# A change to a kernel

A Trainium2 kernel in raw Bass. Each change is traced through the code before it is run; then its result is given, and at the end why.

## The inputs

From the reference program:

~~~python
kernel_name = 'mk_adaln_attn_ffn_d1_seqx_r4_4112a3'
~~~

The reference program's inputs, by name, type and shape:

~~~text
x: float32 [8, 256, 512]
cond_2048: float32 [8, 512]
L0_cond_Wq: float32 [256, 256]
L0_cond_Wk: float32 [256, 256]
L0_cond_Wv: float32 [256, 256]
L0_cond_b: float32 [1]
L0_attn_Wq: float32 [512, 512]
L0_attn_Wk: float32 [512, 512]
L0_attn_Wv: float32 [512, 512]
L0_attn_Wo: float32 [512, 512]
L0_cond2_W_ih: float32 [512, 1536]
L0_cond2_W_hh: float32 [512, 1536]
L0_cond2_b_ih: float32 [1536]
L0_cond2_b_hh: float32 [1536]
L0_ffn_gate_w: float32 [8, 512]
L0_ffn_gate_b: float32 [8]
L0_ffn_bias: float32 [8]
L0_ffn_w1: float32 [8, 352, 512]
L0_ffn_b1: float32 [8, 352]
L0_ffn_w2: float32 [8, 512, 352]
L0_ffn_b2: float32 [8, 512]
~~~

## The kernel

This version passes the check below. Parts that the changes do not touch are left out, as marked.

~~~python
from contextlib import ExitStack
import concourse.bass as bass
from concourse import mybir
F32 = mybir.dt.float32
F16 = mybir.dt.float16
BF16 = mybir.dt.bfloat16
I32 = mybir.dt.int32
ALU = mybir.AluOpType
ACT = mybir.ActivationFunctionType
AX = mybir.AxisListType
P = 128
B, S, D = 8, 256, 512
KD = D // P
# ... lines 14 to 22 left out
NQ = G3 // P
NE, HF = 8, 352
TOK = B * S
FC = (HF + P - 1) // P
HL = HF - (FC - 1) * P
SPT = 32
TT = SPT * B
NT = S // SPT
HFP = FC * P
EH = NE // 2
C_ID = 0
C_DESC8 = C_ID + P
C_ALL = C_DESC8 + NE
# ... lines 36 to 46 left out
def program(nc, ins, out):
    ctx = ExitStack()
    with ctx:
        def sb(stack, name, shape, dt=F32):
            return stack.enter_context(nc.sbuf_tensor(name, shape, dt))
        def sem(stack, name):
            return stack.enter_context(nc.semaphore(name))
        ps = ctx.enter_context(nc.psum_tensor("ps", [P, 8, 512], F32))
        cst = sb(ctx, "cst", [P, C_ALL])
        x1T = sb(ctx, "x1T", [P, KD, S, B])
        ident = cst[:, C_ID:C_ID + P]
        att = ExitStack()
        with att:
            hT = sb(att, "hT", [P, KD, B, S])
            first_attention_uniform_and_general(nc, ins, ps, cst, ident, x1T, hT, sb, sem)
            second_attention(nc, ins, ps, cst, ident, x1T, hT, sb, sem)
        gru_and_ffn(nc, ins, out, ps, cst, ident, x1T, sb, sem)
def first_attention_uniform_and_general(nc, ins, ps, cst, ident, x1T, hT, sb, sem):
    st = ExitStack()
    with st:
# ... lines 67 to 71 left out
        top = sb(st, "top", [B, 1])
# ... lines 73 to 102 left out
        with nc.Block() as block:
            @block.sync
            def _(sp):
                sp.dma_start(mask[:, :], ins["cond"]).then_inc(d_mask, 16)
                sp.dma_start(b0[:, :], ins["cond_b"]).then_inc(d_mask, 16)
                sp.dma_start(cst[:, :], ins["consts"]).then_inc(d_cst, 16)
# ... lines 109 to 113 left out
                sp.dma_start(wv[:, :, :], ins["cond_WvT"].rearrange("(k p) o -> p k o", p=P)).then_inc(d_wv, 16)
                sp.dma_start(x1T[:, :, :, :].rearrange("p k s b -> p k (s b)"),
                             ins["xT"].rearrange("(k p) n -> p k n", p=P)).then_inc(d_xT, 16)
# ... lines 117 to 122 left out
            def _(dve):
                n = [0]
                def step(ins_):
                    n[0] += 1
                    ins_.then_inc(v_step, 1)
                    dve.wait_ge(v_step, n[0])
# ... lines 129 to 140 left out
                nc.vector.scalar_tensor_tensor(out=bias[:, :], in0=mask[:, :], scalar=bz[:, 0:1],
                                               in1=pen[:, :], op0=ALU.mult, op1=ALU.add).then_inc(v_rows, 1)
# ... lines 143 to 158 left out
            def _(pe):
# ... lines 160 to 166 left out
                for b in range(B):
                    bank = b % 4
# ... lines 169 to 309 left out
def second_attention(nc, ins, ps, cst, ident, x1T, hT, sb, sem):
    st = ExitStack()
    with st:
# ... lines 313 to 323 left out
        tmp = sb(st, "tmp", [P, KD, S])
# ... lines 325 to 355 left out
        v_d = sem(st, "v_d")
# ... lines 357 to 368 left out
        with nc.Block() as block:
            @block.sync
            def _(sp):
                sp.dma_start(tab[:, :], ins["table"]).then_inc(d_tab, 16)
                for t, name in ((wq, "attn_WqT"), (wk, "attn_WkT"), (wv, "attn_WvT"), (wo, "attn_WoT")):
                    sp.dma_start(t[:, :, :], ins[name].rearrange("(k p) o -> p k o", p=P)).then_inc(d_w, 16)
# ... lines 375 to 381 left out
            def _(pe):
# ... lines 383 to 387 left out
                def scores(b, r, h):
                    n = b * (2 * NH) + r * NH + h
                    bank = h % 4
# ... lines 391 to 412 left out
                with pe.Fori(0, B) as b:
# ... lines 414 to 436 left out
                    for h in range(NH + 1):
                        if h < NH:
                            scores(b, 0, h)
                        if h >= 1:
                            g = h - 1
                            pe.wait_ge(v_d, b * NH + g + 1)
# ... lines 443 to 452 left out
                    for h in range(NH + 2):
# ... lines 454 to 456 left out
                        if 0 <= g < NH:
# ... lines 458 to 464 left out
                            bank = 4 + g % 2
# ... lines 466 to 492 left out
            def _(act):
                def exps(b, r, h):
# ... lines 495 to 506 left out
                    bank = h % 4
# ... lines 508 to 547 left out
            def _(dve):
# ... lines 549 to 558 left out
                def maxima(b, r, h):
                    n = b * (2 * NH) + r * NH + h
                    dve.wait_ge(p_s, n + 2)
                    bank = h % 4
# ... lines 563 to 570 left out
                with dve.Fori(0, B) as b:
# ... lines 572 to 586 left out
                    for h in range(NH + 1):
                        if h < NH:
                            maxima(b, 0, h)
                        if h >= 1:
                            g = h - 1
                            recip(b, 0, g)
                            nc.vector.tensor_copy(rdiag[:, g, :, g], rl[:, 0, g, :]).then_inc(v_d, 1)
                    dve.wait_ge(p_c, (b + 1) * NH)
                    c = [0]
                    def step(i_):
                        c[0] += 1
                        i_.then_inc(v_k, 1)
                        dve.drain()
# ... lines 600 to 639 left out
                            nc.vector.tensor_scalar(En[:, g % 2, P:P + S], E[:, g % 2, P:P + S], rl[:, 1, g, 1:2],
                                                    None, ALU.mult).then_inc(v_n, 1)
                    for m in range(KD):
                        dve.wait_ge(p_o, b * KD + m + 1)
                        xv = x1T[:, m, :, bass.ds(b, 1)].rearrange("p s a -> p (s a)")
                        nc.vector.tensor_tensor(xv, ps[:, m, 0:S], xv, ALU.add).then_inc(v_x, 1)
K_STEPS = 2 + 2 * (HEAVY // 8) + 5 * (HEAVY % 8)
# ... lines 647 to 653 stand in the diff
DOWN_AT = [[max(REST_AT[i] + 1, DOWN_FIRST + (2 * i + half) * (DOWN_LAST - DOWN_FIRST + 1) // (2 * NCH))
            for half in range(2)] for i in range(NCH)]
BCAST_AT = [GATE_AT[e * FC] - 2 for e in range(NE)]
B2_AT = 5
TB = max(sum(ACT_AT[j] <= REST_AT[i] for j in range(i, NCH)) for i in range(NCH))
RING = max(sum(CAST_AT[j] <= DOWN_AT[i][1] for j in range(i, NCH)) for i in range(NCH))
assert all(UP_AT[i] > ACT_AT[i - 2] - 1 for i in range(2, NCH))
assert all(CAST_AT[i] > DOWN_AT[i - RING][1] for i in range(RING, NCH))
assert all(ACT_AT[i] > REST_AT[i - TB] for i in range(TB, NCH))
assert all(BCAST_AT[e] > BCAST_AT[e - 1] + 1 for e in range(1, NE)) and BCAST_AT[0] >= 4
assert all(BCAST_AT[e] + 1 > GATE_AT[(e - 1) * FC - 1] for e in range(2, NE))
assert DOWN_AT[NCH - 1][1] < SPT - 2
R_STEPS = 17
def gru_and_ffn(nc, ins, out, ps, cst, ident, x1T, sb, sem):
    top = ExitStack()
    with top:
        whf = sb(top, "whf", [P, KD, G3])
        w1f = sb(top, "w1f", [P, KD, 2, EH * HFP])
        w2f = sb(top, "w2f", [P, FC, 2, EH * D])
        gi = sb(top, "gi", [P, NQ, SPT, B])
        h32 = sb(top, "h32", [P, KD, B])
        hp = sb(top, "hp", [P, KD, 2, B], F16)
        gwp = sb(top, "gwp", [P, KD, 2, NE], F16)
        b1 = sb(top, "b1", [P, FC, NE])
# ... lines 678 to 693 stand in the diff
        stage = sb(st, "stage", [P, 4, TT])
        tmp = sb(st, "wtmp", [P, EH * D])
        bgi = sb(st, "bgi", [P, 2, NQ])
# ... lines 697 to 706 stand in the diff
        d_g = [sem(st, f"q_gi{j}") for j in range(4)]
        v_z = sem(st, "q_zero")
        v_b = sem(st, "q_bias")
        v_a = sem(st, "q_v")
        p_a = sem(st, "q_p")
        p_i = sem(st, "q_pi")
        a_i = sem(st, "q_ai")
        with nc.Block() as block:
            @block.sync
            def _(sp):
                sp.dma_start(wi[:, :, :], ins["W_ih"].rearrange("(k p) n -> p k n", p=P)).then_inc(d_i, 16)
                sp.dma_start(bgi[:, 0, :], ins["b_ih"]).then_inc(d_s, 16)
                sp.dma_start(bgi[:, 1, :], ins["b_hh"]).then_inc(d_s, 16)
                sp.dma_start(h32[:, :, :], ins["condT"].rearrange("(k p) b -> p k b", p=P)).then_inc(d_s, 16)
                sp.dma_start(gw[:, :, :], ins["gate_wT"].rearrange("(k p) e -> p k e", p=P)).then_inc(d_s, 16)
# ... lines 722 to 727 stand in the diff
                    sp.dma_start(b1[0:rows, c, :], ins["b1T"][c * P:c * P + rows]).then_inc(d_s, 16)
                sp.dma_start(whf[:, :, :], ins["W_hh"].rearrange("(k p) n -> p k n", p=P)).then_inc(d_w, 16)
                for k in range(KD):
                    sp.dma_start(w1f[:, k, :, :].rearrange("p a (e h) -> p (a e) h", h=HFP)[:, :, 0:HF],
                                 ins["w1T"][k * P:(k + 1) * P, :].rearrange("p (e h) -> p e h", h=HF)).then_inc(d_w, 16)
                for c in range(FC):
                    rows = P if c < FC - 1 else HL
                    sp.dma_start(w2f[0:rows, c, :, :].rearrange("p a n -> p (a n)"),
                                 ins["w2T"][c * P:c * P + rows].rearrange("p e d -> p (e d)")).then_inc(d_w, 16)
                with sp.Fori(0, NT) as t:
                    for q in range(NQ):
                        sp.wait_ge(a_i, t * NQ + q + 2)
                        sp.dma_start(gi_d[:, q, bass.ds(t * SPT, SPT), :].rearrange("p s b -> p (s b)"),
                                     stage[:, q % 4, :]).then_inc(d_g[q % 4], 16)
                for j in range(4):
                    sp.wait_ge(d_g[j], 16 * NT * NQ // 4 + 16)
            @block.tensor
            def _(pe):
                pe.wait_ge(d_i, 16)
                pe.wait_ge(v_a, 9)
                for i in range(6):
                    last = nc.tensor.transpose(ps[0:1, 6 + i // 3, (i % 3) * P:(i % 3 + 1) * P], mxa[:, i:i + 1], ident)
# ... lines 750 to 752 left out
                with pe.Fori(0, NT) as t:
                    for q in range(NQ):
                        if q < 4:
                            pe.wait_ge(a_i, t * NQ + 1)
                        else:
                            pe.wait_ge(a_i, t * NQ + q - 2)
# ... lines 759 to 765 left out
            def _(act):
                act.wait_ge(v_b, 1)
                act.nop().then_inc(a_i, 1)
                with act.Fori(0, NT) as t:
                    for q in range(NQ):
                        act.wait_ge(d_g[q % 4], t * (16 * NQ // 4) + 16 * (q // 4) + 16)
                        act.wait_ge(p_i, t * NQ + q + 1)
# ... lines 773 to 775 left out
            def _(pool):
                for j in range(4):
                    pool.nop().then_inc(d_g[j], 16)
                nc.gpsimd.memset(w1f[:, :, :, :].rearrange("p k a (e h) -> p (k a e) h", h=HFP)[:, :, HF:HFP], 0.0)\
                    .then_inc(v_z, 1)
                pool.wait_ge(v_z, 1)
                nc.gpsimd.memset(w2f[HL:P, FC - 1, :, :], 0.0).then_inc(v_z, 1)
                pool.wait_ge(v_z, 2)
                nc.gpsimd.memset(b1[:, :, :], 0.0).then_inc(v_z, 1)
            @block.vector
            def _(dve):
                n = [0]
                def step(i_):
                    n[0] += 1
                    i_.then_inc(v_a, 1)
                    dve.wait_ge(v_a, n[0])
# ... lines 792 to 807 stand in the diff
                    big(mx[:, O_WHH, k:k + 1], whf[:, k, :])
                    big(mx[:, O_W1, k:k + 1], w1f[:, k, :, :])
                for c in range(FC):
                    last = big(mx[:, O_W2, c:c + 1], w2f[:, c, :, :])
                step(last)
                step(nc.vector.tensor_reduce(mxa[:, :], mx[:, :, :], AX.X, ALU.max))
# ... lines 814 to 823 left out
                step(nc.vector.tensor_scalar(sc[:, 0:6], ps[:, 6, 0:6], 1e-6, None, ALU.max))
                def pow2(i, j):
                    step(nc.vector.tensor_scalar(sc[:, i:j].bitcast(I32), sc[:, i:j].bitcast(I32), 0x7F800000, None,
                                                 ALU.bitwise_and))
                def times(o, a, b, f=1.0):
                    step(nc.vector.tensor_scalar(sc[:, o:o + 1], sc[:, a:a + 1], sc[:, b:b + 1], f, ALU.mult, ALU.mult))
                def inverse(o, a, f=1.0):
                    step(nc.vector.reciprocal(sc[:, o:o + 1], sc[:, a:a + 1]))
                    if f != 1.0:
                        step(nc.vector.tensor_scalar(sc[:, o:o + 1], sc[:, o:o + 1], f, None, ALU.mult))
# ... lines 834 to 839 stand in the diff
                pow2(S_U, S_U + 1)
                step(nc.vector.reciprocal(sc[:, S_U:S_U + 1], sc[:, S_U:S_U + 1]))
                step(nc.vector.tensor_scalar(sc[:, S_U:S_U + 1], sc[:, S_U:S_U + 1], 2.0 ** 14, None, ALU.mult))
                times(S_T, S_WHH, S_H)
                inverse(S_UNG, S_T)
                times(S_UN1I, S_W1, S_H)
                inverse(S_UN1, S_UN1I)
                times(S_CB, S_U, S_UN1)
                times(S_UN2I, S_W2, S_U)
                inverse(S_UN2, S_UN2I)
                times(S_T, S_GW, S_H)
                inverse(S_UNR, S_T)
                def split(f32, s, width):
                    t = tmp[:, 0:width]
                    half = f32.bitcast(F16)
                    step(nc.vector.tensor_scalar(t, f32, sc[:, s:s + 1], None, ALU.mult))
                    step(nc.vector.tensor_copy(half[:, 0:width], t))
                    step(nc.vector.tensor_tensor(half[:, width:2 * width], t, half[:, 0:width], ALU.subtract))
                for k in range(KD):
                    split(whf[:, k, :], S_WHH, G3)
                for k in range(KD):
                    for a in range(2):
                        split(w1f[:, k, a, :], S_W1, EH * HFP)
# ... lines 863 to 868 stand in the diff
                step(nc.vector.tensor_scalar(gw[:, :, :], gw[:, :, :], sc[:, S_GW:S_GW + 1], None, ALU.mult))
                step(nc.vector.tensor_copy(gwp[:, :, 0, :], gw[:, :, :]))
                step(nc.vector.tensor_tensor(gwp[:, :, 1, :], gw[:, :, :], gwp[:, :, 0, :], ALU.subtract))
# ... lines 872 to 878 stand in the diff
    st = ExitStack()
    with st:
        s1 = sb(st, "s1", [P, 2, KD, B])
        rz = sb(st, "rz", [P, 2, KD, B])
        cn = sb(st, "cn", [P, KD, B])
# ... lines 884 to 890 stand in the diff
        m1 = sb(st, "m1", [P, 2])
        m2 = sb(st, "m2", [P, 2])
        o1 = sb(st, "o1", [P, 2, NE])
        o2 = sb(st, "o2", [P, 2, NE])
        cd = sb(st, "cd", [P, 2, NE])
        cm = sb(st, "cm", [P, 2])
# ... lines 897 to 900 left out
        cb = sb(st, "cb", [P, 2, TT])
        sg = sb(st, "sg", [P, 2, TT])
        tb = sb(st, "tb", [P, TB, TT])
        hh = sb(st, "hh", [P, RING, 2, TT], F16)
        d_g = [sem(st, "d_g0"), sem(st, "d_g1")]
        p_r = sem(st, "p_r")
        p_n = sem(st, "p_n")
        p_z = sem(st, "p_z")
        v_sr = sem(st, "v_sr")
# ... lines 910 to 918 stand in the diff
        v_cur = sem(st, "v_cur")
        p_sc = sem(st, "p_sc")
        v_rt = sem(st, "v_rt")
        a_g = sem(st, "a_g")
        p_ct = sem(st, "p_ct")
        v_ct = sem(st, "v_ct")
        p_bc = sem(st, "p_bc")
        a_cb = sem(st, "a_cb")
        p_up = sem(st, "p_up")
        a_sg = sem(st, "a_sg")
        v_t = sem(st, "v_t")
        v_u = sem(st, "v_u")
        a_h = sem(st, "a_h")
        g_l = sem(st, "g_l")
        p_dn = sem(st, "p_dn")
        v_y = sem(st, "v_y")
        d_o = sem(st, "d_o")
        def ready(eng, s, count):
            eng.wait_ge(s, count + 1)
        def start(eng, *sems):
            for s in sems:
                eng.nop().then_inc(s, 1)
        with nc.Block() as block:
            @block.sync
            def _(sp):
                def load(t, half):
                    s0 = half * (SPT // 2)
                    sp.dma_start(gi[:, :, s0:s0 + SPT // 2, :].rearrange("p q s b -> p q (s b)"),
                                 gi_d[:, :, bass.ds(t * SPT + s0, SPT // 2), :].rearrange("p q s b -> p q (s b)"))\
                        .then_inc(d_g[half], 16)
# ... lines 949 to 965 left out
                sp.wait_ge(d_o, 16 * NT)
            @block.tensor
            def _(pe):
# ... lines 969 to 997 left out
                def ffn_slice(f, s):
                    if s == 0:
                        ready(pe, v_cur, f + 1)
                        ready(pe, a_cb, f * NE)
                        for g in range(2):
                            for k in range(KD):
                                for hq in range(2):
                                    last = nc.tensor.matmul(
                                        ps[:, 3, g * 2 * NE:(g + 1) * 2 * NE],
                                        cur[:, k, hq, g * P // B:(g + 1) * P // B, :].rearrange("p s b -> p (s b)"),
                                        gwp[:, k, :, :].rearrange("p a e -> p (a e)"),
                                        start=(k == 0 and hq == 0 and g == 0), stop=(k == KD - 1 and hq == 1),
                                        skip_group_check=True)
                        last.then_inc(p_sc, 1)
                    if s == 3:
                        ready(pe, v_rt, (f + 1) * R_STEPS)
                        for g in range(2):
                            last = nc.tensor.transpose(ps[0:NE, 3, g * P:(g + 1) * P], comb[:, g, :], ident)
                        last.then_inc(p_ct, 1)
                    if B2_AT <= s < B2_AT + KD:
                        second_biases(f, s - B2_AT)
                    for e in range(NE):
                        if BCAST_AT[e] == s:
                            if e == 0:
                                ready(pe, v_ct, f + 1)
                            ready(pe, a_cb, f * NE + e)
                            nc.tensor.matmul(ps[:, 3, 0:TT], ident[0:NE, e:e + 1].broadcast_to((NE, P)),
                                             combT[:, :], start=True, stop=True).then_inc(p_bc, 1)
                    for i in range(NCH):
                        if UP_AT[i] == s:
                            up(f, i)
                        for half in range(2):
                            if DOWN_AT[i][half] == s:
# ... lines 1031 to 1042 stand in the diff
                    products(0, 0).then_inc(p_r, 1)
                    products(1, 2).then_inc(p_n, 1)
                    products(2, 1).then_inc(p_z, 1)
                def tile(t, recur, ffn):
                    for s in range(SPT):
                        if recur:
                            step(t * SPT + s)
                        if ffn:
                            ffn_slice(t - 1, s)
                start(pe, p_r, p_n, p_z, p_sc, p_ct, p_bc, p_up, p_dn)
                tile(0, True, False)
                with pe.Fori(1, NT) as t:
                    tile(t, True, True)
# ... lines 1056 to 1071 stand in the diff
                    nc.scalar.activation(nxt[:, :, :, s, :].rearrange("p k a b -> p (k a) b"),
# ... lines 1073 to 1079 stand in the diff
                    for i in range(NCH):
                        e, c = i // FC, i % FC
                        if ACT_AT[i] == s:
                            ready(act, p_up, f * NCH + i + 1)
                            ready(act, v_t, f * NCH + max(i - 1, 0))
                            nc.scalar.activation(sg[:, i % 2, :], ps[:, 6 + i % 2, 0:TT], ACT.Sigmoid,
                                                 bias=b1[:, c, e:e + 1],
                                                 scale=sc[:, S_UN1:S_UN1 + 1]).then_inc(a_sg, 1)
                    for e in range(NE):
                        if BCAST_AT[e] + 1 == s:
                            ready(act, p_bc, f * NE + e + 1)
                            ready(act, v_u, f * NCH + max((e - 1) * FC, 0))
                            nc.scalar.activation(cb[:, e % 2, :], ps[:, 3, 0:TT], ACT.Copy,
                                                 scale=sc[:, S_CB:S_CB + 1]).then_inc(a_cb, 1)
                    for i in range(NCH):
                        if CAST_AT[i] == s:
                            ready(act, v_u, f * NCH + i + 1)
                            ready(act, p_dn, f * NCH + max(i - RING + 1, 0))
                            nc.scalar.activation(hh[:, i % RING, 0, :], tb[:, i % TB, :], ACT.Copy).then_inc(a_h, 1)
# ... lines 1099 to 1107 stand in the diff
                with act.Fori(1, NT) as t:
                    tile(t, True, True)
# ... lines 1110 to 1140 stand in the diff
                    return ps[:, bank, 0:KD * 2 * B].rearrange("p (g a b) -> p g a b", a=2, b=B)
                un_g = sc[:, S_UNG:S_UNG + 1]
                def add_scaled(o, products_, addend, done):
                    nc.vector.scalar_tensor_tensor(out=o, in0=products_, scalar=un_g, in1=addend,
                                                   op0=ALU.mult, op1=ALU.add).then_inc(done, 1)
                def step(n, s):
                    ready(dve, p_r, n + 1)
                    add_scaled(s1[:, 0, :, :], of_bank(0)[:, :, 0, :], gi[:, 0:KD, s, :], v_sr)
                    ready(dve, v_sr, n * 2 + 1)
                    add_scaled(s1[:, 0, :, :], of_bank(0)[:, :, 1, :], s1[:, 0, :, :], v_sr)
                    ready(dve, a_r, n + 1)
                    ready(dve, p_n, n + 1)
# ... lines 1153 to 1179 stand in the diff
                bc = lambda x: x.unsqueeze(2).broadcast_to((P, 2, NE))
                desc = cst[:, C_DESC8:C_DESC8 + NE].unsqueeze(1).broadcast_to((P, 2, NE))
                def choose(f, s):
                    c = [{0: 0, 1: 7, 2: 14}[s]]
                    def link(i_):
                        c[0] += 1
                        i_.then_inc(v_rt, 1)
                        ready(dve, v_rt, f * R_STEPS + c[0])
                    sp = ps[:, 3, 0:4 * NE].rearrange("p (g a e) -> p g a e", g=2, a=2)
                    un = sc[:, S_UNR:S_UNR + 1]
                    tt = nc.vector.tensor_tensor
                    if s == 0:
                        ready(dve, p_sc, f + 1)
                        link(nc.vector.scalar_tensor_tensor(out=scr[:, :, :], in0=sp[:, :, 0, :], scalar=un,
                                                            in1=gb[:, :].unsqueeze(1).broadcast_to((P, 2, NE)),
                                                            op0=ALU.mult, op1=ALU.add))
                        link(nc.vector.scalar_tensor_tensor(out=scr[:, :, :], in0=sp[:, :, 1, :], scalar=un,
                                                            in1=scr[:, :, :], op0=ALU.mult, op1=ALU.add))
# ... lines 1198 to 1202 left out
                    if s == 1:
                        link(nc.vector.scalar_tensor_tensor(out=scr[:, :, :], in0=o1[:, :, :], scalar=-3e38,
                                                            in1=scr[:, :, :], op0=ALU.mult, op1=ALU.add))
# ... lines 1206 to 1210 left out
                        link(tt(dg[:, :], m1[:, :], m2[:, :], ALU.subtract))
                    if s == 2:
# ... lines 1213 to 1215 left out
                        link(tt(comb[:, :, :], o1[:, :, :], o2[:, :, :], ALU.add))
                def ffn_slice(f, s):
                    if s < 3:
                        choose(f, s)
                    if s == 3:
                        ready(dve, p_ct, f + 1)
# ... lines 1222 to 1238 stand in the diff
                        for m in range(2 * (s - SPT + 2), 2 * (s - SPT + 2) + 2):
                            xr = x1T[:, m, bass.ds(f * SPT, SPT), :].rearrange("p s b -> p (s b)")
                            nc.vector.scalar_tensor_tensor(out=xr, in0=ps[:, 4 + m // 2, (m % 2) * TT:(m % 2 + 1) * TT],
                                                           scalar=sc[:, S_UN2:S_UN2 + 1], in1=xr,
                                                           op0=ALU.mult, op1=ALU.add).then_inc(v_y, 1)
                def tile(t, recur, ffn):
                    for s in range(SPT):
                        if recur:
                            if s % (SPT // 2) == 0:
                                dve.wait_ge(d_g[s // (SPT // 2)], t * 16 + 16)
                            step(t * SPT + s, s)
                        if ffn:
                            ffn_slice(t - 1, s)
                    if recur:
                        ready(dve, a_ar, t * SPT + SPT)
                        if ffn:
                            ready(dve, p_up, t * NCH)
# ... lines 1256 to 1262 stand in the diff
                tile(NT, False, True)
def constants():
    import numpy as np
    i = np.arange(P)
    own = np.concatenate([np.eye(P, dtype=np.float32),
                          np.broadcast_to(np.arange(NE, 0, -1, dtype=np.float32), (P, NE))], axis=1)
# ... lines 1269 to 1287 left out
def kernel(x, cond_2048, L0_cond_Wq, L0_cond_Wk, L0_cond_Wv, L0_cond_b, L0_attn_Wq, L0_attn_Wk, L0_attn_Wv,
# ... lines 1289 to 1294 left out
    heads = [n(w).reshape(NH, DH1, KS, P).transpose(0, 3, 2, 1) for w in (L0_cond_Wq, L0_cond_Wk, L0_cond_Wv)]
    own, table = constants()
    arrays = {
# ... lines 1298 to 1300 left out
        "xT": n(x).transpose(2, 1, 0).reshape(D, S * B),
        "cond": n(cond_2048),
        "condT": n(cond_2048).T,
        "cond_b": np.broadcast_to(n(L0_cond_b).reshape(1, 1), (B, 1)),
        "cond_WvT": n(L0_cond_Wv).T,
        "cond_Wh": np.stack(heads, axis=3),
        "attn_WqT": n(L0_attn_Wq).T,
        "attn_WkT": n(L0_attn_Wk).T,
        "attn_WvT": n(L0_attn_Wv).T,
        "attn_WoT": n(L0_attn_Wo).T,
        "W_ih": n(L0_cond2_W_ih),
# ... lines 1312 to 1317 stand in the diff
        "w1T": n(L0_ffn_w1).transpose(2, 0, 1).reshape(D, NE * HF),
        "b1T": n(L0_ffn_b1).T,
        "w2T": n(L0_ffn_w2).transpose(2, 0, 1),
        "b2": n(L0_ffn_b2),
    }
    arrays = {k: np.ascontiguousarray(v) for k, v in arrays.items()}
    nc = bacc.Bacc("TRN2", target_bir_lowering=False, num_devices=1)
    ins = {k: nc.dram_tensor(f"in_{k}", v.shape, mybir.dt.from_np(v.dtype), kind="ExternalInput").ap()
           for k, v in arrays.items()}
    out = nc.dram_tensor("out_0", (D, S * B), F32, kind="ExternalOutput").ap()
    program(nc, ins, out)
    r = run_bass_kernel_spmd(nc, [{f"in_{k}": v for k, v in arrays.items()}], core_ids=[0])
    got = r.results[0]["out_0"]
    return np.ascontiguousarray(got.reshape(D, S, B).transpose(2, 1, 0))
~~~

## The check

Each version is built for the chip and then run in the instruction-level simulator with its race detector on. The run must end, and the outputs must be finite and agree with the reference within bounds. A version can fail by a data race, a semaphore race, a deadlock, NaN or inf, wrong values, a read of memory that it has not written, or a refusal by the build. The simulator fills memory that was never written with NaN and refuses most reads of bytes that still belong to an earlier tile. The race detector takes semaphore waits and drains, with what follows from them, as order. Queue order serves between TensorE's matmuls and transposes, except in the row-tile case below; on another engine it does not order a compute instruction's write after an earlier compute instruction's read, whatever the distance. It also counts as data races, when nothing orders them, two engines on one PSUM bank and 32-partition quadrant, reads included; two matmuls from different row tiles of one tiling mode into one bank and quadrant; and two Pool instructions in which different Q7 cores both read or both write the same 16 partitions, the cores being counted from each operand's start partition. A wait on an engine's compute instruction covers its earlier compute instructions. Most reads of SBUF or PSUM bytes last written under another tensor's name are refused, padding included.

## Change 1, to the kernel above

~~~diff
--- before.py
+++ after.py
@@ -647,7 +647,7 @@
 NCH = NE * FC
 UP_AT = [1 + i for i in range(NCH)]
 ACT_AT = [x + 1 for x in UP_AT]
-GATE_AT = [max(ACT_AT[i], 6 + 2 * (i // FC) + i % FC // 2) for i in range(NCH)]
+GATE_AT = [max(ACT_AT[i] + 1, 6 + 2 * (i // FC) + i % FC // 2) for i in range(NCH)]
 CAST_AT = [x + 1 for x in GATE_AT]
 REST_AT = [x + 2 for x in GATE_AT]
 DOWN_FIRST, DOWN_LAST = 9, SPT - 3
@@ -678,16 +678,17 @@
         b1s = sb(top, "b1s", [P, FC, NE])
         b2 = sb(top, "b2", [NE, D])
         gb = sb(top, "gb", [P, NE])
-        bhn = sb(top, "bhn", [P, KD, B])
+        bhp = sb(top, "bhp", [2, D], F16)
+        ones2 = sb(top, "ones2", [2, 2 * B], F16)
         sc = sb(top, "sc", [P, N_SC])
         gi_d = nc.dram_tensor("gi_d", [P, NQ, S, B], F32).ap()
-        prepare(nc, ins, ps, cst, ident, x1T, whf, w1f, w2f, gi_d, h32, hp, gwp, b1, b1s, b2, gb, bhn, sc, sb, sem)
+        prepare(nc, ins, ps, cst, ident, x1T, whf, w1f, w2f, gi_d, h32, hp, gwp, b1, b1s, b2, gb, bhp, ones2, sc, sb, sem)
         recurrence_and_ffn(nc, ins, out, ps, cst, ident, x1T, whf, w1f, w2f, gi, gi_d, h32, hp, gwp, b1, b1s, b2, gb,
-                           bhn, sc, sb, sem)
+                           bhp, ones2, sc, sb, sem)
 O_WHH, O_H, O_W1, O_W2, O_GW, O_B1 = range(6)
-S_H, S_WHH, S_W1, S_W2, S_GW, S_UNG, S_UN1, S_UN1I, S_CB, S_UN2, S_UN2I, S_UNR, S_U, S_T = range(6, 20)
-N_SC = 20
-def prepare(nc, ins, ps, cst, ident, x1T, whf, w1f, w2f, gi_d, h32, hp, gwp, b1, b1s, b2, gb, bhn, sc, sb, sem):
+S_H, S_NH, S_WHH, S_W1, S_W2, S_GW, S_UNG, S_UN1, S_UN1I, S_CB, S_UN2, S_UN2I, S_UNR, S_U, S_T = range(6, 21)
+N_SC = 21
+def prepare(nc, ins, ps, cst, ident, x1T, whf, w1f, w2f, gi_d, h32, hp, gwp, b1, b1s, b2, gb, bhp, ones2, sc, sb, sem):
     st = ExitStack()
     with st:
         wi = sb(st, "wi", [P, KD, G3])
@@ -697,10 +698,11 @@
         bsum = sb(st, "bsum", [P, NQ])
         gw = sb(st, "gw", [P, KD, NE])
         gb2 = sb(st, "gb2", [P, 2, NE])
-        mx = sb(st, "mx", [P, 6, 4])
+        mx = sb(st, "mx", [P, 6, KD + 1])
         mxa = sb(st, "mxa", [P, 6])
         mx1 = sb(st, "mx1", [1, 6])
         ones1 = sb(st, "ones1", [1, P])
+        bh32 = sb(st, "bh32", [2, D])
         d_i = sem(st, "q_wi")
         d_s = sem(st, "q_small")
         d_w = sem(st, "q_big")
@@ -722,6 +724,7 @@
                 sp.dma_start(gb2[:, 0, :], ins["gate_b"].broadcast_to((P, NE))).then_inc(d_s, 16)
                 sp.dma_start(gb2[:, 1, :], ins["bias"].broadcast_to((P, NE))).then_inc(d_s, 16)
                 sp.dma_start(b2[:, :], ins["b2"]).then_inc(d_s, 16)
+                sp.dma_start(bh32[:, :], ins["b_hh_n"].broadcast_to((2, D))).then_inc(d_s, 16)
                 sp.wait_ge(v_z, 3)
                 for c in range(FC):
                     rows = P if c < FC - 1 else HL
@@ -792,16 +795,17 @@
                 def big(o, i_):
                     return nc.vector.tensor_reduce(o, i_, AX.XY if len(i_.shape) == 3 else AX.X, ALU.max,
                                                    apply_absolute_value=True)
-                dve.wait_ge(d_s, 16 * (7 + FC))
+                dve.wait_ge(d_s, 16 * (8 + FC))
                 step(nc.vector.tensor_copy(bsum[:, :], bgi[:, 0, :]))
                 nc.vector.tensor_tensor(bsum[:, 0:2 * KD], bgi[:, 0, 0:2 * KD], bgi[:, 1, 0:2 * KD], ALU.add)\
                     .then_inc(v_b, 1)
-                step(nc.vector.tensor_copy(bhn[:, :, :], bgi[:, 1, 2 * KD:NQ].unsqueeze(2).broadcast_to((P, KD, B))))
+                step(nc.vector.memset(ones2[:, :], 0.0))
                 step(nc.vector.tensor_tensor(gb[:, :], gb2[:, 0, :], gb2[:, 1, :], ALU.add))
                 step(nc.vector.memset(mx[:, :, :], 0.0))
                 step(nc.vector.memset(ones1[:, :], 1.0))
                 big(mx[:, O_H, 0:1], h32[:, :, :])
                 big(mx[:, O_GW, 0:1], gw[:, :, :])
+                big(mx[:, O_WHH, KD:KD + 1], bgi[:, 1, 2 * KD:NQ])
                 step(big(mx[:, O_B1, 0:1], b1[:, :, :]))
                 dve.wait_ge(d_w, 16 * (1 + KD + FC))
                 for k in range(KD):
@@ -834,6 +838,7 @@
                 pow2(0, 6)
                 for o, a in ((S_H, O_H), (S_WHH, O_WHH), (S_W1, O_W1), (S_W2, O_W2), (S_GW, O_GW)):
                     inverse(o, a, 2.0 ** 14)
+                step(nc.vector.tensor_scalar(sc[:, S_NH:S_NH + 1], sc[:, S_H:S_H + 1], -1.0, None, ALU.mult))
                 times(S_T, O_W1, O_H, 4.0 * D)
                 step(nc.vector.scalar_tensor_tensor(out=sc[:, S_U:S_U + 1], in0=sc[:, O_B1:O_B1 + 1], scalar=2.0,
                                                     in1=sc[:, S_T:S_T + 1], op0=ALU.mult, op1=ALU.add))
@@ -863,6 +868,14 @@
                 for c in range(FC):
                     for a in range(2):
                         split(w2f[:, c, a, :], S_W2, EH * D)
+                bhi = tmp[0:2, 0:D // 2].bitcast(F16)
+                step(nc.vector.tensor_copy(ones2[:, 0:B], sc[0:2, S_H:S_H + 1].broadcast_to((2, B))))
+                step(nc.vector.tensor_scalar(bh32[:, :], bh32[:, :], sc[0:2, S_WHH:S_WHH + 1], None, ALU.mult))
+                step(nc.vector.tensor_copy(bhi, bh32[:, :]))
+                step(nc.vector.tensor_tensor(bh32[:, :], bh32[:, :], bhi, ALU.subtract))
+                step(nc.vector.tensor_scalar(bh32[:, :], bh32[:, :], ident[0:2, 1:2], None, ALU.mult))
+                step(nc.vector.scalar_tensor_tensor(out=bhp[:, :], in0=bhi, scalar=ident[0:2, 0:1],
+                                                    in1=bh32[:, :], op0=ALU.mult, op1=ALU.add))
                 step(nc.vector.tensor_scalar(h32[:, :, :], h32[:, :, :], sc[:, S_H:S_H + 1], None, ALU.mult))
                 step(nc.vector.tensor_copy(hp[:, :, 0, :], h32[:, :, :]))
                 step(nc.vector.tensor_tensor(hp[:, :, 1, :], h32[:, :, :], hp[:, :, 0, :], ALU.subtract))
@@ -872,7 +885,7 @@
                 step(nc.vector.tensor_scalar(b1s[:, :, :], b1[:, :, :], sc[:, S_UN1I:S_UN1I + 1], None, ALU.mult))
                 step(nc.vector.tensor_scalar(b2[:, :], b2[:, :], sc[0:NE, S_UN2I:S_UN2I + 1], None, ALU.mult))
 def recurrence_and_ffn(nc, ins, out, ps, cst, ident, x1T, whf, w1f, w2f, gi, gi_d, h32, hp, gwp, b1, b1s, b2, gb,
-                       bhn, sc, sb, sem):
+                       bhp, ones2, sc, sb, sem):
     whp = whf[:, :, :].bitcast(F16).rearrange("p k (w q n) -> p k w q n", w=2, q=3)
     w1p = w1f[:, :, :, :].rearrange("p k a n -> p (k a) n").bitcast(F16)
     w2p = w2f[:, :, :, :].rearrange("p c a n -> p (c a) n").bitcast(F16)
@@ -884,7 +897,8 @@
         ab = sb(st, "ab", [P, KD, 2, B])
         hn = sb(st, "hn", [P, KD, B])
         nn = sb(st, "nn", [P, KD, B])
-        dh = sb(st, "dh", [P, KD, B])
+        omz = sb(st, "omz", [P, KD, B])
+        zh = sb(st, "zh", [P, KD, B])
         nxt = sb(st, "nxt", [P, KD, 2, SPT, B], F16)
         cur = sb(st, "cur", [P, KD, 2, SPT, B], F16)
         scr = sb(st, "scr", [P, 2, NE])
@@ -910,9 +924,8 @@
         a_r = sem(st, "a_r")
         v_sz = sem(st, "v_sz")
         a_z = sem(st, "a_z")
-        g_c = sem(st, "g_c")
         v_ab = sem(st, "v_ab")
-        v_d = sem(st, "v_d")
+        v_z = sem(st, "v_z")
         a_t = sem(st, "a_t")
         v_h = sem(st, "v_h")
         a_ar = sem(st, "a_ar")
@@ -1031,12 +1044,16 @@
                                 down(f, i, half)
                 def products(bank, q):
                     for g in range(KD):
+                        if q == 2:
+                            nc.tensor.matmul(ps[:, bank, g * 2 * B:(g + 1) * 2 * B], bhp[:, g * P:(g + 1) * P],
+                                             ones2[:, :], start=True, stop=False)
                         for k in range(KD):
                             for w in range(2):
                                 last = nc.tensor.matmul(ps[:, bank, g * 2 * B:(g + 1) * 2 * B],
                                                         whp[:, k, w, q, g * P:(g + 1) * P],
                                                         hp[:, k, :, :].rearrange("p a b -> p (a b)"),
-                                                        start=(k == 0 and w == 0), stop=(k == KD - 1 and w == 1))
+                                                        start=(k == 0 and w == 0 and q != 2),
+                                                        stop=(k == KD - 1 and w == 1))
                     return last
                 def step(n):
                     ready(pe, v_h, n * 4)
@@ -1056,16 +1073,17 @@
                 tile(NT, False, True)
             @block.scalar
             def _(act):
-                def step(n, t, s):
+                def step(n):
                     def unary(o, i_, func, done):
                         nc.scalar.activation(o.rearrange("p g b -> p (g b)"), i_.rearrange("p g b -> p (g b)"), func)\
                             .then_inc(done, 1)
                     ready(act, v_sr, (n + 1) * 2)
                     unary(rz[:, 0, :, :], s1[:, 0, :, :], ACT.Sigmoid, a_r)
+                    ready(act, v_sz, (n + 1) * 2)
+                    unary(rz[:, 1, :, :], s1[:, 1, :, :], ACT.Sigmoid, a_z)
                     ready(act, v_ab, (n + 1) * 3)
                     unary(nn[:, :, :], hn[:, :, :], ACT.Tanh, a_t)
-                    ready(act, v_sz, (n + 1) * 2)
-                    unary(rz[:, 1, :, :], s1[:, 1, :, :], ACT.Sigmoid, a_z)
+                def keep(n, t, s):
                     ready(act, v_h, (n + 1) * 4)
                     if s == 0:
                         ready(act, v_cur, t)
@@ -1073,7 +1091,7 @@
                                          hp[:, :, :, :].rearrange("p k a b -> p (k a) b"), ACT.Copy)\
                         .then_inc(a_ar, 1)
                 def ffn_slice(f, s):
-                    if s == 1:
+                    if s == 2:
                         ready(act, v_rt, f * R_STEPS + 14)
                         nc.scalar.activation(g1[:, 0, :], dg[:, :], ACT.Sigmoid)
                         nc.scalar.activation(g1[:, 1, :], dg[:, :], ACT.Sigmoid, scale=-1.0).then_inc(a_g, 1)
@@ -1099,9 +1117,11 @@
                 def tile(t, recur, ffn):
                     for s in range(SPT):
                         if recur:
-                            step(t * SPT + s, t, s)
+                            step(t * SPT + s)
                         if ffn:
                             ffn_slice(t - 1, s)
+                        if recur:
+                            keep(t * SPT + s, t, s)
                 act.preload_act_table_set("sigmoid_and_others")
                 start(act, a_r, a_z, a_t, a_ar, a_g, a_cb, a_sg, a_h)
                 tile(0, True, False)
@@ -1110,31 +1130,19 @@
                 tile(NT, False, True)
             @block.gpsimd
             def _(pool):
-                def step(n, s):
-                    ready(pool, a_r, n + 1)
-                    nc.gpsimd.tensor_tensor(cn[:, :, :], rz[:, 0, :, :], bhn[:, :, :], ALU.mult).then_inc(g_c, 1)
-                    ready(pool, g_c, n * 2 + 1)
-                    nc.gpsimd.tensor_tensor(cn[:, :, :], cn[:, :, :], gi[:, 2 * KD:NQ, s, :], ALU.add)\
-                        .then_inc(g_c, 1)
                 def ffn_slice(f, s):
                     for i in range(NCH):
                         if REST_AT[i] == s:
                             ready(pool, a_h, f * NCH + i + 1)
                             nc.gpsimd.tensor_tensor(hh[:, i % RING, 1, :], tb[:, i % TB, :], hh[:, i % RING, 0, :],
                                                     ALU.subtract).then_inc(g_l, 1)
-                def tile(t, recur, ffn):
+                def tile(t):
                     for s in range(SPT):
-                        if recur:
-                            if s % (SPT // 2) == 0:
-                                pool.wait_ge(d_g[s // (SPT // 2)], t * 16 + 16)
-                            step(t * SPT + s, s)
-                        if ffn:
-                            ffn_slice(t - 1, s)
-                start(pool, g_c, g_l)
-                tile(0, True, False)
+                        ffn_slice(t - 1, s)
+                start(pool, g_l)
                 with pool.Fori(1, NT) as t:
-                    tile(t, True, True)
-                tile(NT, False, True)
+                    tile(t)
+                tile(NT)
             @block.vector
             def _(dve):
                 def of_bank(bank):
@@ -1153,27 +1161,25 @@
                     nc.vector.tensor_tensor(ab[:, :, :, :], of_bank(1),
                                             rz[:, 0, :, :].unsqueeze(2).broadcast_to((P, KD, 2, B)), ALU.mult)\
                         .then_inc(v_ab, 1)
+                    ready(dve, p_z, n + 1)
+                    add_scaled(s1[:, 1, :, :], of_bank(2)[:, :, 0, :], gi[:, KD:2 * KD, s, :], v_sz)
                     ready(dve, v_ab, n * 3 + 1)
-                    ready(dve, g_c, (n + 1) * 2)
-                    add_scaled(hn[:, :, :], ab[:, :, 0, :], cn[:, :, :], v_ab)
+                    add_scaled(hn[:, :, :], ab[:, :, 0, :], gi[:, 2 * KD:NQ, s, :], v_ab)
+                    ready(dve, v_sz, n * 2 + 1)
+                    add_scaled(s1[:, 1, :, :], of_bank(2)[:, :, 1, :], s1[:, 1, :, :], v_sz)
                     ready(dve, v_ab, n * 3 + 2)
                     add_scaled(hn[:, :, :], ab[:, :, 1, :], hn[:, :, :], v_ab)
-                    ready(dve, p_z, n + 1)
-                    add_scaled(s1[:, 1, :, :], of_bank(2)[:, :, 0, :], gi[:, KD:2 * KD, s, :], v_sz)
-                    ready(dve, v_sz, n * 2 + 1)
-                    add_scaled(s1[:, 1, :, :], of_bank(2)[:, :, 1, :], s1[:, 1, :, :], v_sz)
+                    ready(dve, a_z, n + 1)
+                    nc.vector.tensor_scalar(omz[:, :, :], rz[:, 1, :, :], sc[:, S_NH:S_NH + 1],
+                                            sc[:, S_H:S_H + 1], ALU.mult, ALU.add).then_inc(v_z, 1)
+                    nc.vector.tensor_tensor(zh[:, :, :], rz[:, 1, :, :], h32[:, :, :], ALU.mult).then_inc(v_z, 1)
+                    ready(dve, v_z, (n + 1) * 2)
                     ready(dve, a_t, n + 1)
-                    nc.vector.tensor_scalar(nn[:, :, :], nn[:, :, :], sc[:, S_H:S_H + 1], None, ALU.mult)\
-                        .then_inc(v_d, 1)
-                    ready(dve, v_d, n * 2 + 1)
-                    nc.vector.tensor_tensor(dh[:, :, :], h32[:, :, :], nn[:, :, :], ALU.subtract).then_inc(v_d, 1)
-                    ready(dve, v_d, n * 2 + 2)
-                    ready(dve, a_z, n + 1)
-                    nc.vector.tensor_tensor(dh[:, :, :], rz[:, 1, :, :], dh[:, :, :], ALU.mult).then_inc(v_h, 1)
+                    nc.vector.tensor_tensor(nn[:, :, :], nn[:, :, :], omz[:, :, :], ALU.mult).then_inc(v_h, 1)
                     ready(dve, a_ar, n)
                     ready(dve, v_h, n * 4 + 1)
-                    nc.vector.tensor_tensor(hp[:, :, 0, :], nn[:, :, :], dh[:, :, :], ALU.add).then_inc(v_h, 1)
-                    nc.vector.tensor_tensor(h32[:, :, :], nn[:, :, :], dh[:, :, :], ALU.add).then_inc(v_h, 1)
+                    nc.vector.tensor_tensor(hp[:, :, 0, :], nn[:, :, :], zh[:, :, :], ALU.add).then_inc(v_h, 1)
+                    nc.vector.tensor_tensor(h32[:, :, :], nn[:, :, :], zh[:, :, :], ALU.add).then_inc(v_h, 1)
                     ready(dve, v_h, n * 4 + 3)
                     nc.vector.tensor_tensor(hp[:, :, 1, :], h32[:, :, :], hp[:, :, 0, :], ALU.subtract)\
                         .then_inc(v_h, 1)
@@ -1222,17 +1228,19 @@
                         nc.vector.tensor_copy(combT[:, :], ps[0:NE, 3, 0:TT]).then_inc(v_ct, 1)
                     for i in range(NCH):
                         e, c = i // FC, i % FC
+                        if GATE_AT[i] == s:
+                            ready(dve, a_cb, f * NE + e + 1)
+                            ready(dve, v_t, f * NCH + i + 1)
+                            nc.vector.tensor_tensor(tb[:, i % TB, :], tb[:, i % TB, :], cb[:, e % 2, :], ALU.mult)\
+                                .then_inc(v_u, 1)
+                    for i in range(NCH):
+                        e, c = i // FC, i % FC
                         if ACT_AT[i] == s:
                             ready(dve, a_sg, f * NCH + i + 1)
                             ready(dve, g_l, f * NCH + max(i - TB + 1, 0))
                             nc.vector.scalar_tensor_tensor(out=tb[:, i % TB, :], in0=ps[:, 6 + i % 2, 0:TT],
                                                            scalar=b1s[:, c, e:e + 1], in1=sg[:, i % 2, :],
                                                            op0=ALU.add, op1=ALU.mult).then_inc(v_t, 1)
-                        if GATE_AT[i] == s:
-                            ready(dve, a_cb, f * NE + e + 1)
-                            ready(dve, v_t, f * NCH + i + 1)
-                            nc.vector.tensor_tensor(tb[:, i % TB, :], tb[:, i % TB, :], cb[:, e % 2, :], ALU.mult)\
-                                .then_inc(v_u, 1)
                     if s >= SPT - 2:
                         if s == SPT - 2:
                             ready(dve, p_dn, (f + 1) * NCH)
@@ -1256,7 +1264,7 @@
                         nc.vector.tensor_copy(cur[:, :, :, :, :].rearrange("p k a s b -> p (k a s b)"),
                                               nxt[:, :, :, :, :].rearrange("p k a s b -> p (k a s b)"))\
                             .then_inc(v_cur, 1)
-                start(dve, v_sr, v_sz, v_ab, v_d, v_h, v_cur, v_rt, v_ct, v_t, v_u, v_y)
+                start(dve, v_sr, v_sz, v_ab, v_z, v_h, v_cur, v_rt, v_ct, v_t, v_u, v_y)
                 tile(0, True, False)
                 with dve.Fori(1, NT) as t:
                     tile(t, True, True)
@@ -1312,6 +1320,7 @@
         "W_hh": n(L0_cond2_W_hh),
         "b_ih": n(L0_cond2_b_ih).reshape(NQ, P).T,
         "b_hh": n(L0_cond2_b_hh).reshape(NQ, P).T,
+        "b_hh_n": n(L0_cond2_b_hh)[2 * D:].reshape(1, D),
         "gate_wT": n(L0_ffn_gate_w).T,
         "gate_b": n(L0_ffn_gate_b).reshape(1, NE),
         "bias": n(L0_ffn_bias).reshape(1, NE),
~~~

### Trace

1. The hunks in order.
- `GATE_AT` becomes at least `ACT_AT[i] + 1`; CAST, REST, DOWN, BCAST, TB and RING derive from it.
- `bhn` gives way to `bhp` [2,512] F16 and `ones2` [2,16] F16. `S_NH` enters, so `N_SC` is 21.
- `mx` grows to five columns; `bh32` [2,512] is added with one more `d_s` DMA.
- DVE preparation builds S_NH, `ones2` and `bhp`.
- `dh` becomes `omz` and `zh`; semaphores `g_c` and `v_d` go, `v_z` comes.
- PE bank 1 groups open with a K=2 bias matmul.
- ACT runs sigmoid z before tanh; the copy into `nxt` moves to `keep`, after `ffn_slice`; the gate sigmoid moves to s == 2.
- Pool loses its recurrence step.
- DVE step is rewritten, and gate multiplies precede the up products.
- Host array `b_hh_n` is added.

2. Schedule. NCH = 24, ACT_AT[i] = 2+i. GATE: 6,6,7,8,8,9,10,10,11,12,13, then i+3, ending at 26, so it is monotone. REST[23] = 28 and DOWN[23] = (29, 29), below SPT-2 = 30. BCAST = 4,6,8,10,13,16,19,22, gaps above 1. For BCAST[e]+1 > GATE[3(e-1)-1]: 9>7, 11>9, 14>11, 17>14, 20>17, 23>20. TB: i=0 has REST 8 and ACT ≤ 8 for j ≤ 6, giving 7; ACT[7] = 9 > 8. RING peaks at 6 (i=2: DOWN 11, GATE ≤ 10 for j = 2..7). All asserts hold.

3. Does `range(6, 21)` match the names? Fifteen names, fifteen values; S_T = 20 fits N_SC = 21. S_NH is written after the loop that inverts S_H, under `step`.

4. Small DMAs: two `bgi`, `h32`, `gw`, two `gb2`, `b2` were 7; `bh32` makes 8, matching `16 * (8 + FC)`. `pe.wait_ge(v_a, 9)`: the memset of `ones2` takes the place of the `bhn` copy, and the new `big` on `bgi` carries no step, so the count to 9 is unchanged. That `big` writes mx column 4 after the mx memset step, and the following `step(big(... O_B1 ...))` covers it before the reduce.

5. Space, in bytes per partition, each rounded to 32. cst 544, x1T 32768, whf 24576, w1f 49152, w2f 49152, gi 12288: 168480. The other top tensors are h32, hp, gwp 384; b1, b1s 192; b2 2048; gb 32; bhp 1024; ones2 32; sc 96: 3808. Prepare adds wi 24576, stage 4096, wtmp 8192, bgi 96, bsum 64, gw 128, gb2 64, mx 128, mxa and mx1 64, ones1 512, bh32 2048: 39968. The total is 212256. The Trainium skill gives about 208 KiB usable, about 212,800, so about 550 bytes remain. It fits, though any reservation above that would matter.

6. Bias values. `bhi` is tmp[0:2], written after the last split is waited for. Then bh32 = low part times ident column 1 (0,1), and bhp = bhi times column 0 (1,0) plus bh32: row 0 high, row 1 low. S_WHH now includes the bias maximum, so the scaled bias stays below 2^15 and fits F16. `ones2[:, 0:B]` holds S_H and the second half stays 0 from the memset. The product is S_WHH*S_H*b in the high half only, undone by `un_g`. S_H must itself fit F16; the lines clamping the maxima are partly left out, but the same scale times |h| up to 1 is already stored in F16 `hp`.

7. PSUM bank 1. Per g the bias matmul starts and the eight following have `start` false for q == 2. The Trainium skill on PSUM says a first_mm clears the bank's bits, not data; earlier g groups are complete by then, so nothing open is lost. K=2 and K=128 both begin at partition 0, so no two distinct row tiles of one mode meet here. Both operands are F16, both [2,...].

8. DVE step, n = 0. It waits p_r, writes s1 r twice, waits a_r and p_n, writes ab (v_ab 1), waits p_z, writes s1 z (v_sz 1), waits v_ab 1, writes hn (2), waits v_sz 1, second s1 z (2), waits v_ab 2, second hn (3). ACT: a_r; at v_sz 2, a_z; at v_ab 3, a_t. No DVE wait before v_ab 3 needs more of ACT than a_r, so there is no cycle. Then omz and zh make v_z 2; the wait on (n+1)*2 precedes nn*omz (v_h 1), then hp high, h32 (3), hp low (4). Counts for n = 100 follow with 4n, 3n, 2n.

9. Is a write after an earlier DVE read left to queue order? omz was read by the v_h 1 instruction, waited on. zh's readers are covered by `ready(dve, v_h, n * 4 + 3)`. h32 is read by zh, covered by v_z, and by the previous hp-low subtract, covered through `ready(dve, a_ar, n)`, because `keep(n-1)` waited v_h 4n. ab and hn readers are covered through a_t. rz z is overwritten by ACT only after v_sz of the new step, which DVE issues after its v_z wait. Closed on all of them.

10. Arithmetic: nn*S_H*(1-z) + z*h32 is the scaled GRU state. The gi n-part carries b_ih only, since bsum adds b_hh to 0:2*KD, so b_hn is multiplied by r once. Correct.

11. `keep` after `ffn_slice`: DVE step n+1 needs ACT's slice n complete. ACT at s waits p_up from PE slice s-1, v_t of i-1, v_u for casts from DVE slice s-1, p_bc from s-1, and v_rt 14 from DVE slice 1 while at s = 2. None needs DVE's later step. DVE's s = 2 choose can wait on a_g, because ACT slice 2 needs only DVE's step 2 before it. `keep` at s = 0 waits v_cur t, made at the end of tile t-1.

12. Gate before product: gate i at s waits v_t i+1, produced at ACT_AT[i] ≤ s-1. With the old formula a gate in the same slice would wait on a later instruction; `ACT_AT[i] + 1` removes that. tb reuse is held by g_l.

13. Pool removal drops its waits on d_g, a_r and g_c. DVE, which now reads gi's n part, has its own `dve.wait_ge(d_g[...])`. The SP waits before overwriting gi lie in lines left out; they are unchanged. A wait on v_h, or on the second v_sz, would cover the new read; the lines do not show which is used. `Fori(1, NT)` plus `tile(NT)` covers f = 0..NT-1.

14. No fault is established. The riskiest new access is DVE's read of gi[:, 2*KD:NQ], fed by the d_g wait at each half, with refill ordering unseen; next is the narrow space margin, 212256 against about 212,800. In-place state updates close at `ready(dve, v_z, (n + 1) * 2)`. The forecast is a pass.

Verdict before the run: it passes the check (chance of passing: 82 in 100).

### Result

The version passed the check.

## Why change 1 passed

A near version read memory that it had not written, or went out of bounds:

~~~text
RuntimeError: Attempt to read data for sbuf tensor sc (id: 80) accessed memory that's potentially conflicting with
  - dg (line 51, 
~~~

From that version to this one:

~~~diff
--- before.py
+++ after.py
@@ -839,4 +839,5 @@
                 for o, a in ((S_H, O_H), (S_WHH, O_WHH), (S_W1, O_W1), (S_W2, O_W2), (S_GW, O_GW)):
                     inverse(o, a, 2.0 ** 14)
+                step(nc.vector.tensor_scalar(sc[:, S_NH:S_NH + 1], sc[:, S_H:S_H + 1], -1.0, None, ALU.mult))
                 times(S_T, O_W1, O_H, 4.0 * D)
                 step(nc.vector.scalar_tensor_tensor(out=sc[:, S_U:S_U + 1], in0=sc[:, O_B1:O_B1 + 1], scalar=2.0,
~~~

The weak point is the new column `S_NH` of `sc`. DVE reads it at every recurrence step as the first scalar of the `omz` instruction: `sc[:, S_NH:S_NH + 1]` with `sc[:, S_H:S_H + 1]`, giving S_H·(1−z).

Among the printed lines, a single one writes that column: `step(nc.vector.tensor_scalar(sc[:, S_NH:S_NH + 1], sc[:, S_H:S_H + 1], -1.0, None, ALU.mult))`. It stands after the loop whose `inverse` calls fill `S_H`, and `step` waits for it. No later printed line overwrites it. `pow2(0, 6)` stops at column 5, and the other scalar lines write their own named columns.

The near version differs by this line alone. Its run was refused on a read of `sc` whose bytes conflict with `dg`. The message is cut off and does not name the reading instruction; likely it is the `omz` one. The `dg` meant is likely an earlier tensor whose space `sc` reuses, since its allocation is not printed.

The deciding rule is the check's, and the message shows it applied: most reads of bytes last written under another tensor's name are refused. What stale bytes would do on a chip was not run.

The trace in hindsight. The forecast was right. Step 3 decided it: it found `S_NH` written "after the loop that inverts S_H, under `step`". Step 14 nevertheless ranked the `gi` read and the space margin as riskiest, and did not name `S_NH`.

Step 11 is brief, not false, where it says ACT slice 2 "needs only DVE's step 2 before it". The gate sigmoid there also waits for `v_rt` 14 from DVE slice 1, a wait that step 11 itself lists, and DVE issues slice 1 before its step 2, so the ordering argument stands.

The space total recounts to 212256 bytes, leaving about 550, but its rounding to 32 bytes was a guess. Step 6 on the size of S_H, step 10 on the use of `bsum` and step 13 on the `gi` refill leaned on left-out lines. The pass settles these for this build and simulator run.

To carry over. When a change adds a named column to a shared scalar tensor and a reader for it, find the line that writes that very column before the first read. Allocating the tensor and widening its index range write nothing.
